# A change to a kernel

A Trainium2 kernel in raw Bass. Each change is traced through the code before it is run; then its result is given, and at the end why.

## The inputs

From the reference program:

~~~python
kernel_name = 'mk_adaln_d2_jaxref_r8_d7e0b1'
~~~

The reference program's inputs, by name, type and shape:

~~~text
L0_attn_x: float32 [1, 2048, 128]
L0_attn_W_q: float32 [128, 128]
L0_attn_W_dkv: float32 [128, 32]
L0_attn_W_uk: float32 [32, 128]
L0_attn_W_uv: float32 [32, 128]
L0_attn_W_o: float32 [128, 128]
L0_attn_ln_gamma: float32 [32]
L0_attn_ln_beta: float32 [32]
L0_ffn_Wr: float32 [8, 128]
L0_ffn_W1: float32 [8, 128, 512]
L0_ffn_W2: float32 [8, 512, 128]
L0_c: float32 [1, 128]
L0_wmod: float32 [128, 768]
L1_attn_Wq: float32 [16, 8, 8]
L1_attn_Wk: float32 [16, 8, 8]
L1_attn_Wv: float32 [16, 8, 8]
L1_attn_Wo: float32 [128, 128]
L1_ffn_gate_w: float32 [8, 128]
L1_ffn_expert_gate: float32 [8, 352, 128]
L1_ffn_expert_up: float32 [8, 352, 128]
L1_ffn_expert_down: float32 [8, 128, 352]
L1_ffn_shared_gate: float32 [352, 128]
L1_ffn_shared_up: float32 [352, 128]
L1_ffn_shared_down: float32 [128, 352]
L1_c: float32 [1, 128]
L1_wmod: float32 [128, 768]
~~~

## The kernel

This version passes the check below. Parts that the changes do not touch are left out, as marked.

~~~python
import numpy as np
import concourse.bass as bass
from concourse import mybir
from concourse.alu_op_type import AluOpType as ALU
from contextlib import ExitStack
F32 = mybir.dt.float32
BF = mybir.dt.bfloat16
U32 = mybir.dt.uint32
I32 = mybir.dt.int32
ACT = mybir.ActivationFunctionType
AX = mybir.AxisListType
P = 128
T = 2048
D = 128
H, HD = 16, 8
TILES = T // P
CH = 512
NC4 = T // CH
TPC = CH // P
LAT = 32
E8 = 8
FF0, FF1 = 512, 352
EPS = 1e-5
NEG = -1e30
SCALE = float(1 / np.sqrt(np.float32(HD)))
GH = 4
NG = H // GH
SHIFT0 = 96
MXBUF = 3
ROWS0 = 2 * T
RTILES1 = 2 * T // P + E8 - 1
ROWS1 = (RTILES1 + 1) * P
C_ID, C_MN, C_MT, C_UP, C_BD, C_I8, C_IT, C_TH, C_SL, C_W = 0, 128, 256, 384, 512, 640, 648, 688, 704, 736
ROW = D + 2
PACK = [("consts", C_W), ("wq0", D), ("wdkv", LAT), ("wo0", D), ("wo1", D), ("wr0", E8), ("wr1", E8), ("w1small", 3 * HD)]
W_PACK = sum(w for _, w in PACK)
W_MOD = 2 + 12 * D
UNITS = [(0, 0), (0, 1), (0, 2), (1, 1), (0, 3), (1, 2), (1, 3), (1, 0),
         (2, 2), (2, 3), (3, 3), (2, 1), (3, 1), (2, 0), (3, 0), (3, 2)]
STEPS = [(g, Q, kb) for g, Q in UNITS for kb in range(TPC * (Q + 1))]
NU, NST = len(UNITS), len(STEPS)
UNIT = [UNITS.index(s[:2]) for s in STEPS]
FIRST = [UNIT.index(u) for u in range(NU)] + [NST]
FIRST_UNIT = [min(u for u, x in enumerate(UNITS) if x[0] == g) for g in range(NG)]
LAST = [max(s for s, x in enumerate(STEPS) if x[0] == g) for g in range(NG)]
TURN_LAG = 3
def max_tiles(g, Q):
    return [(g, Q, j, qb, c) for qb in range(TPC) for j in range(GH) for c in range(Q + 1)]
def max_width(m):
    return CH if m[4] < m[1] else (m[3] + 1) * P
def step_off(s):
    return max(0, STEPS[s][2] * P - STEPS[s][1] * CH)
def schedule():
    base, due = [], []
    for u, (g, Q) in enumerate(UNITS):
        for m in max_tiles(g, Q):
            base.append(("max", m))
            if due and due[0][0] <= len(base):
                base.append(("turn", due.pop(0)[1]))
        due.append((len(base) + TURN_LAG, u))
    base += [("turn", u) for _, u in due]
    pe = dve = act = 0.0
    out, rot = [], []
    k = s = half = 0
    lat = 0.1
    ready = [1e9] * NU
    free = [0.0] * MXBUF
    last_max, exp_done = {}, [0.0, 0.0]
    loaded = [0.0, 45.0] + [1e9] * NG
    norms = []
    normed = [0] * NC4
    while k < len(base) or s < NST or norms:
        b = len(rot) % MXBUF
# ... lines 74 to 81 stand in the diff
                Q = UNITS[x][1]
                normed[Q] += 1
# ... lines 84 to 90 stand in the diff
        if k < len(base):
            kind, x = base[k]
            t_max = max(pe, free[b] + lat)
            if kind == "max":
                t_max = max(t_max, loaded[x[0]] if x[0] else (0.0, 5.0, 12.0, 12.0)[x[1]])
            else:
                t_max = max(t_max, last_max[x] + .6)
        if t_max <= t_step + 0.2 and k < len(base):
            pe = t_max
            if kind == "max":
                w = max_width(x)
                pe += w / 2400 + .003
                dve = max(dve, pe + lat + .1) + .075 + w * .00104
# ... lines 104 to 112 stand in the diff
        else:
            pe = t_step
            w = CH - step_off(s)
            pe += 2 * w / 2400 + (.09 if STEPS[s][2] >= TPC * STEPS[s][1] else 0)
            act = max(act, pe + lat + .1) + .19 + 2 * w * .000833
            exp_done[half] = act
            out.append(("scores", s, half))
            if half == 1:
                if s:
                    out.append(("av", s - 1))
                    pe += 4 * (CH - step_off(s - 1)) / 2400
                    if s - 1 in LAST:
                        loaded[LAST.index(s - 1) + 2] = pe + 26
                    if s in FIRST:
                        norms.append((pe + 3, "norm", UNIT[s] - 1))
                s += 1
                if s == NST:
                    out.append(("av", NST - 1))
                    norms.append((pe + 3, "norm", NU - 1))
            half ^= 1
# ... lines 133 to 138 stand in the diff
    def __init__(self, sem):
        self.sem, self.value = sem, 0
    def next(self, n=1):
        self.value += n
        return self.value
def open_first(nc, m, dram):
    with ExitStack() as ctx:
        sb = lambda n, s, d=F32: ctx.enter_context(nc.sbuf_tensor(n, s, d))
        free_q, free_k = (t[1][:].bitcast(F32).rearrange("p j t -> p (j t)") for t in (m.QS, m.KS))
        xn, hT = free_q[:, 0:T].rearrange("p (b d) -> p b d", d=D), free_q[:, T:2 * T]
        mod, sign = free_k[:, 0:W_MOD], free_k[:, W_MOD:W_MOD + 4 * D]
        cen, sq = (free_k[:, W_MOD + 8 * D + i * CH:W_MOD + 8 * D + (i + 1) * CH].rearrange("p (b l) -> p b l", l=LAT) for i in range(2))
        cosT, sinT = sb("cosT", [P, T]), sb("sinT", [P, T])
        scol, sbc = sb("scol", [P, 2]), sb("sbc", [P, 2, P])
        qf, res = ([sb(f"{k}{i}", [P, CH]) for i in range(2)] for k in ("qf", "res"))
        tmp = [sb(f"tmp{i}", [P, 2, CH]) for i in range(2)]
        latn, latT = sb("latn", [P, TILES, LAT]), sb("latT", [LAT, T])
        mean, a, root, y, t = (sb(f"lat_{k}", [P, TILES]) for k in ("mean", "a", "root", "y", "t"))
        ln = LayerNorm(nc, ctx, m, 0, xn)
        parts, bank = m.parts, m.bank
        steps = [(i, c) for i in range(2) for c in range(NC4)]
        NS = len(steps)
        wmod = lambda l, part: mod[:, 2 + (6 * l + part) * D:2 + (6 * l + part + 1) * D]
        mod_loaded, pack_loaded, tables, pool_set = (m.sem(n) for n in ("mod_loaded", "pack_loaded", "tables", "pool_set"))
        x_loaded = [m.sem(f"x_loaded{c}") for c in range(NC4)]
        silu_done, bc_done, cols_ready, rows_ready, rows_out = (m.sem(n) for n in ("silu_done", "bc_done", "cols_ready", "rows_ready", "rows_out"))
        gates, modc_ready, weights_ready = Count(m.sem("gates_chain")), Count(m.sem("modc_ready")), m.sem("weights_ready")
        names = "turned ht_ready lat_ready lat_var lat_root latn_ready latT_turned latT_ready v_ready v_out proj_ready proj_used cos_done hi_done r_done mid_done lo_done".split()
        qf_ready = [m.sem(f"pj_qf_ready{i}") for i in range(2)]
        (turned, ht_ready, lat_ready, lat_var, lat_root, latn_ready, latT_turned, latT_ready, v_ready, v_out, proj_ready,
         proj_used, cos_done, hi_done, r_done, mid_done, lo_done) = (m.sem("pj_" + k) for k in names)
        chain = m.pj_chain
        VBANK = (1, 2, 4, 3)
        product = lambda n: (bank[5], bank[7])[n % 2]
        rotated = lambda n: (bank[6], bank[0])[n % 2]
        cols = lambda c: slice(c * CH, (c + 1) * CH)
        def add_turned(eng, n):
            eng.wait_ge(cos_done, n + 1)
            eng.wait_ge(proj_used, n + 1)
            if n >= 2:
                eng.wait_ge(r_done, n - 1)
                eng.wait_ge(hi_done, n - 1)
            eng.tensor_tensor(qf[n % 2][:], tmp[n % 2][:, 0], tmp[n % 2][:, 1], ALU.add).then_inc(qf_ready[n % 2], 1)
        with nc.Block() as block:
            @block.sync
            def _(sp):
                sp.dma_start(mod, dram["mod"]).then_inc(mod_loaded, 16)
                for c in range(NC4):
                    sp.dma_start(m.x[:, 4 * c:4 * c + 4], dram["x"].rearrange("(b p) d -> p b d", p=P)[:, 4 * c:4 * c + 4]).then_inc(x_loaded[c], 16)
                sp.dma_start(m.pack[:], dram["pack"]).then_inc(pack_loaded, 16)
                sp.dma_start(m.lpack[:], dram["lpack"]).then_inc(pack_loaded, 16)
                for dst, key in ((cosT, "cos"), (sinT, "sin")):
                    sp.dma_start(dst[:], dram[key]).then_inc(tables, 16)
                sp.wait_ge(pool_set, 2)
                sp.dma_start(m.KS[0][SHIFT0:SHIFT0 + 2 * GH], dram["zo"]).then_inc(m.sem("ones_in0"), 16)
                for c in range(2):
                    sp.wait_ge(lo_done, c + 1)
                    store(sp, m, 0, dram, 0, cols(c), m.sem(f"q_stored{c}"))
                    sp.wait_ge(m.sem(f"q_stored{c}"), 16)
                    load_q(sp, m, 0, dram, 0, cols(c), m.sem(f"first_in{c}"))
                sp.wait_ge(lo_done, NC4)
                store(sp, m, 0, dram, 0, slice(T // 2, T), m.sem("q_stored2"))
                sp.wait_ge(lo_done, NC4 + 1)
                store(sp, m, 0, dram, 1, cols(0), m.sem("stored0"))
                sp.wait_ge(m.sem("stored0"), 16)
                load_k(sp, m, 0, dram, 0, cols(0), m.sem("first_in0"))
                sp.wait_ge(lo_done, NC4 + 2)
                store(sp, m, 0, dram, 1, cols(1), m.sem("stored1"))
                sp.wait_ge(m.sem("q_stored2"), 16)
                load_q(sp, m, 0, dram, 0, slice(T // 2, T), m.sem("first_in2"))
                sp.wait_ge(lo_done, NS)
                store(sp, m, 0, dram, 1, slice(T // 2, T), m.sem("stored2"))
            @block.tensor
            def _(pe):
                def turn(c):
                    if c >= 2:
                        pe.wait_ge(ht_ready, c - 1)
# ... lines 216 to 247 left out
                for l in range(2):
                    for i, part in enumerate((0, 1, 3, 4)):
# ... lines 250 to 252 left out
                turn(0)
                turn(1)
                latent(0)
                turn(2)
                latent(1)
                turn(3)
# ... lines 259 to 270 left out
                for c in range(NC4):
                    pe.wait_ge(latT_ready, c + 1)
                    heads(NC4 + c)
                    if c == 0:
                        pe.wait_ge(bc_done, 2)
                        for l in range(2):
                            for i, part in enumerate((2, 5)):
# ... lines 278 to 284 left out
            def _(act):
# ... lines 286 to 290 left out
                def hi(n):
                    i, c = steps[n]
                    act.wait_ge(qf_ready[n % 2], n // 2 + 1)
                    act.copy(parts[i][:, 0, cols(c)], qf[n % 2][:]).then_inc(hi_done, 1)
                def mid(n):
                    i, c = steps[n]
                    act.wait_ge(r_done, n + 1)
                    act.copy(parts[i][:, 1, cols(c)], res[n % 2][:]).then_inc(mid_done, 1)
# ... lines 299 to 302 left out
                def v_rows(c):
                    act.wait_ge(v_ready, c + 1)
                    act.copy(m.vall[:, c * TPC:(c + 1) * TPC], bank[VBANK[c]].rearrange("p (b d) -> p b d", d=D)).then_inc(v_out, 1)
# ... lines 306 to 329 left out
                for c in range(NC4):
                    split(NC4 + c)
                    if c == 1:
                        act.wait_ge(rows_ready, 1)
                        act.copy(m.gates[:].rearrange("p a d -> p (a d)"), bank[3]).then_inc(rows_out, 1)
# ... lines 335 to 338 left out
            def _(v):
# ... lines 340 to 379 left out
                v.memset(m.maskN[:, 0:CH - P], 0.).then_inc(weights_ready, 1)
                v.tensor_copy(m.maskN[:, CH - P:], m.consts[:, C_MN:C_MN + P]).then_inc(weights_ready, 1)
# ... lines 382 to 388 left out
                lat = bank[4].rearrange("p (b l) -> p b l", l=LAT)
                v.wait_ge(lat_ready, NC4)
                v.tensor_reduce(mean[:], lat, AX.X, ALU.add).then_inc(chain.sem, 1)
# ... lines 392 to 394 left out
                v.tensor_tensor(cen, lat, mean[:].unsqueeze(2).to_broadcast([P, TILES, LAT]), ALU.subtract).then_inc(chain.sem, 1)
# ... lines 396 to 425 left out
            def _(g):
                for z, rows in enumerate((m.KS[0], m.QS[0])):
# ... lines 428 to 452 left out
class LayerNorm:
    def __init__(self, nc, ctx, m, n, xn):
        self.xn, self.taken = xn, 0
        self.roots = (0, NC4, NC4 + 1, 2 * NC4 + 1)[n]
        sb = lambda name, s: ctx.enter_context(nc.sbuf_tensor(f"{name}_ln{n}", s, F32))
# ... lines 458 to 495 left out
def open_second(nc, m, dram):
    with ExitStack() as ctx:
        sb = lambda name, s, d=F32: ctx.enter_context(nc.sbuf_tensor(f"{name}_pj1", s, d))
        hT, xn, got = sb("hT", [P, T]), sb("xn", [P, TILES, D]), sb("got", [P, TILES, 2, D])
        res = [sb(f"res{i}", [P, CH]) for i in range(2)]
# ... lines 501 to 507 left out
        cols = lambda c: slice(c * CH, (c + 1) * CH)
        with nc.Block() as block:
# ... lines 510 to 525 left out
            def _(pe):
                def turn(c):
# ... lines 528 to 547 left out
                turn(0)
                for c in range(NC4):
                    heads(c)
                    if c + 1 < NC4:
                        turn(c + 1)
                    values(c)
            @block.scalar
            def _(act):
# ... lines 556 to 558 left out
                def hi(n):
                    i, c = steps[n]
                    act.wait_ge(proj_ready, n + 1)
                    act.copy(parts[i][:, 0, cols(c)], product(n)).then_inc(hi_done, 1)
                def mid(n):
                    i, c = steps[n]
                    act.wait_ge(r_done, n + 1)
                    act.copy(parts[i][:, 1, cols(c)], res[n % 2][:]).then_inc(mid_done, 1)
                def v_rows(c):
                    act.wait_ge(v_ready, c + 1)
                    act.copy(m.vall[:, c * TPC:(c + 1) * TPC], bank[2 + c % 2].rearrange("p (b d) -> p b d", d=D)).then_inc(v_out, 1)
# ... lines 570 to 608 left out
                    if c + 2 < NC4:
                        invert(c + 2)
                    residue(2 * c + 1)
            @block.gpsimd
            def _(g):
                for n, (i, c) in enumerate(steps):
                    g.wait_ge(mid_done, n + 1)
                    g.tensor_tensor(parts[i][:, 2, cols(c)], res[n % 2][:], parts[i][:, 1, cols(c)], ALU.subtract).then_inc(lo_done, 1)
Q_LOADS, K_LOADS = 9, 3
LOADS = 1 + Q_LOADS + K_LOADS
UNDER_WAY = 3
PER_SEM = [len(range(z, LOADS, UNDER_WAY)) for z in range(UNDER_WAY)]
def store(sp, m, L, dram, i, cols, done):
    dst = bass.AP(dram[f"{('q_parts', 'k_parts')[i]}{L}"].tensor, cols.start, [[T, P], [P * T, 3], [1, cols.stop - cols.start]])
    sp.dma_start(dst, m.parts[i][:, :, cols]).then_inc(done, 16)
def clear_shift(eng, m, dram, p, done):
    eng.dma_start(m.QS[p][SHIFT0:SHIFT0 + 2 * GH], bass.AP(dram["zrow"].tensor, 0, [[T, 2 * GH], [0, GH], [1, T]])).then_inc(done, 16)
def load_q(eng, m, L, dram, g, cols, done):
    for a in range(3):
        for b in range(3):
            r = (3 * a + b) * HD
            eng.dma_start(m.QS[g % 2][r:r + HD, :, cols], bass.AP(
                dram[f"q_parts{L}"].tensor, (a * P + g * GH) * T + cols.start,
                [[H * T, HD], [T, GH], [1, cols.stop - cols.start]])).then_inc(done, 16)
def load_k(eng, m, L, dram, g, cols, done):
    for a in range(3):
        r = 3 * a * HD
        eng.dma_start(m.KS[g % 2][r:r + 3 * HD, :, cols], bass.AP(
            dram[f"k_parts{L}"].tensor, g * GH * T + cols.start,
            [[H * T, 3 * HD], [T, GH], [1, cols.stop - cols.start]])).then_inc(done, 16)
def load_group(eng, m, L, dram, g, done, before):
    q, k = (dram[f"{n}_parts{L}"].tensor for n in "qk")
    moves = [(m.QS[g % 2][SHIFT0:SHIFT0 + 2 * GH], bass.AP(dram["zrow"].tensor, 0, [[T, 2 * GH], [0, GH], [1, T]]))]
    for a in range(3):
        for b in range(3):
            r = (3 * a + b) * HD
            moves.append((m.QS[g % 2][r:r + HD], bass.AP(q, (a * P + g * GH) * T, [[H * T, HD], [T, GH], [1, T]])))
    for a in range(3):
        r = 3 * a * HD
        moves.append((m.KS[g % 2][r:r + 3 * HD], bass.AP(k, g * GH * T, [[H * T, 3 * HD], [T, GH], [1, T]])))
    for n, (dst, src) in enumerate(moves):
        if n >= UNDER_WAY:
            eng.wait_ge(done[n % UNDER_WAY], 16 * (before * PER_SEM[n % UNDER_WAY] + n // UNDER_WAY))
        eng.dma_start(dst, src).then_inc(done[n % UNDER_WAY], 16)
def load_rows(sp, m, L, dram, got):
    for c in range(NC4):
        sp.dma_start(got[:, c * TPC:(c + 1) * TPC].rearrange("p b i d -> p b (i d)"),
                     dram[f"eo{L}"][0:2 * T].rearrange("(b p i) d -> p b (i d)", p=P, i=2)[:, c * TPC:(c + 1) * TPC]).then_inc(m.sem(f"rows_back{c}"), 16)
def add_rows(v, m, L, c, got):
    added = m.sem("cb_added")
    v.wait_ge(m.sem(f"rows_back{c}"), 16 * (L + 1))
    for i in range(2):
        xs = m.x[:, c * TPC:(c + 1) * TPC]
        v.tensor_tensor(xs, xs, got[:, c * TPC:(c + 1) * TPC, i], ALU.add).then_inc(added, 1)
        v.wait_ge(added, 2 * (L * NC4 + c) + i + 1)
def attention(nc, m, L, dram, weight_loads, ln):
    with ExitStack() as ctx:
        sb = lambda name, s, d=F32: ctx.enter_context(nc.sbuf_tensor(f"{name}_at{L}", s, d))
        QS, KS = m.QS, m.KS
        VS = m.VS
        probs = sb("probs", [P, 2, GH, CH])
        avs = sb("avs", [P, 2, CH])
        mxp = sb("mxp", [P, 4, GH * TPC, NC4])
        mx = sb("mx", [P, 4, GH * TPC])
        nsh = sb("nsh", [P, 4, TPC, 2 * GH], BF)
        shrow = sb("shrow", [2 * GH, 4, CH], BF)
        junk = sb("junk", [P, MXBUF, CH])
        att, attT, rec = sb("att", [P, TILES, H, HD]), sb("attT", [P, CH]), sb("rec", [P, 2, TPC, GH])
        st, mxb, avb = m.st, m.mxb, m.avb
        s_ = m.sem
        weights_in = s_("weights_in")
        kq_loaded = [[s_(f"kq_loaded{p}_{z}") for z in range(UNDER_WAY)] for p in range(2)]
        loads_before = lambda g: L * (1 + g % 2) + (g + 1) // 2 - 1
        v_copied = [s_(f"v_copied{p}") for p in range(2)]
        st_ready = [s_(f"st_ready{i}") for i in range(2)]
        exp_done = [s_(f"exp_done{i}") for i in range(2)]
# ... lines 685 to 691 stand in the diff
        first_count = [(Q_LOADS + K_LOADS) * (L + 1) + L * (z == 0) for z in range(3)]
        first_use = [min(u for u, x in enumerate(UNITS) if x[0] == 0 and x[1] >= z) for z in range(3)]
        pool_set = s_("pool_set")
        with nc.Block() as block:
            @block.sync
            def _(sp):
                for z, part in ((1, slice(CH, 2 * CH)), (2, slice(T // 2, T))):
                    sp.wait_ge(s_(f"stored{z}"), 16 * (1 + 2 * L))
                    if L:
                        load_q(sp, m, L, dram, 0, part, first_in[z])
                    load_k(sp, m, L, dram, 0, part, first_in[z])
                loads = list(weight_loads)
                for item in ORDER:
                    if item[0] == "rot" and ROT[item[1]][0] == "turn":
                        u = ROT[item[1]][1]
                        g, Q = UNITS[u]
                        sp.wait_ge(shift_row, UB + u + 1)
                        sp.dma_start(QS[g % 2][SHIFT0:SHIFT0 + 2 * GH, :, Q * CH:(Q + 1) * CH],
                                     shrow[:, u % 4, :].unsqueeze(1).to_broadcast([2 * GH, GH, CH])).then_inc(shift_set[u % 4], 16)
                        if u > 1:
                            for dst, src in loads[:2]:
                                sp.dma_start(dst, src).then_inc(weights_in, 16)
                            del loads[:2]
                sp.wait_ge(weights_in, 16 * m.weights_total)
            @block.gpsimd
            def _(g):
                def copy_values(gg):
                    p = gg % 2
                    g.tensor_copy(VS[p][:, :, :, 0:HD], m.vall[:, :, gg * GH * HD:(gg + 1) * GH * HD].rearrange(
                        "p b (h d) -> p b h d", d=HD)).then_inc(v_copied[p], 1)
                    g.wait_ge(v_copied[p], GB + gg // 2 + 1)
                g.wait_ge(s_("stored2"), 16 * (1 + 2 * L))
                copy_values(0)
                if L == 0:
                    for z, rows in enumerate((KS[1], QS[1])):
                        g.memset(rows[64:P].bitcast(F32), 0.).then_inc(pool_set, 1)
                        g.wait_ge(pool_set, 5 + z)
                    g.dma_start(KS[1][SHIFT0:SHIFT0 + 2 * GH], dram["zo"]).then_inc(s_("ones_in1"), 16)
                g.wait_ge(shift_set[0], 16 * (L * (NU // 4) + 1))
                load_group(g, m, L, dram, 1, kq_loaded[1], loads_before(1))
                if L == 0:
                    g.memset(VS[1][:], 0.).then_inc(pool_set, 1)
                    g.wait_ge(pool_set, 7)
                    g.memset(VS[1][:, :, :, HD:HD + 1], 1.).then_inc(pool_set, 1)
                    g.wait_ge(pool_set, 8)
                copy_values(1)
                for gg in range(2, NG):
                    g.wait_ge(av_done, 2 + SB + LAST[gg - 2] + 1)
                    load_group(g, m, L, dram, gg, kq_loaded[gg % 2], loads_before(gg))
                    copy_values(gg)
            @block.tensor
            def _(pe):
                if L == 0:
                    pe.sem_inc(av_done, 2)
# ... lines 746 to 752 stand in the diff
                        if (qb, j, c) == (0, 0, 0):
                            u = UNITS.index((gg, Q))
                            if gg == 0:
                                for z in range(3):
                                    if u == first_use[z]:
                                        pe.wait_ge(first_in[z], 16 * first_count[z])
                            elif u == FIRST_UNIT[gg]:
                                for z in range(UNDER_WAY):
                                    pe.wait_ge(kq_loaded[p][z], 16 * PER_SEM[z] * (loads_before(gg) + 1))
                            if L == 0 and u == FIRST_UNIT[gg] and gg < 2:
                                pe.wait_ge(s_(f"ones_in{gg}"), 16)
                        for z in range(0, P, 32):
                            mm = pe.matmul(buf[z:z + 32, 0:w], QS[p][:, j, (4 * Q + qb) * P + z:(4 * Q + qb) * P + z + 32],
                                           KS[p][:, j, c * CH:c * CH + w], start=True, stop=True, tile_position=(0, z), skip_group_check=True)
                        mm.then_inc(mx_ready, 1)
                    elif kind == "turn":
                        pe.wait_ge(shift_split, UB + x + 1)
                        for qb in range(TPC):
# ... lines 771 to 783 stand in the diff
                    else:
                        pe.wait_ge(av_free, UB + x + 1)
                        for qb in range(TPC):
                            mm = pe.transpose(buf[:, qb * P:(qb + 1) * P], avs[:, x % 2, qb * P:(qb + 1) * P], m.consts[:, C_ID:C_ID + P])
                        mm.then_inc(mx_ready, 1)
                def scores(s, half):
                    gg, Q, kb = STEPS[s]
                    p, off, diag = gg % 2, step_off(s), kb >= TPC * Q
                    if s:
                        pe.wait_ge(exp_done[half], SB + s)
                    for y in range(2):
                        j = 2 * half + y
                        for z in range(0, P, 32):
                            mm = pe.matmul(st[half][z:z + 32, y, off:CH], KS[p][:, j, kb * P + z:kb * P + z + 32],
                                           QS[p][:, j, Q * CH + off:(Q + 1) * CH], start=True, stop=True, tile_position=(0, z), skip_group_check=True)
                        if diag:
                            for z in range(0, P, 32):
                                mm = pe.matmul(st[half][z:z + 32, y, off:off + P], m.identb[:, z:z + 32], m.maskTb[:],
                                               start=False, stop=True, tile_position=(0, z), skip_group_check=True)
                    mm.then_inc(st_ready[half], 1)
                def values(s):
                    gg, Q, kb = STEPS[s]
                    u, p, off = UNIT[s], gg % 2, step_off(s)
                    if kb == 0:
                        pe.wait_ge(v_copied[p], GB + gg // 2 + 1)
                        if u:
                            pe.wait_ge(av_free, UB + u)
                    for half in range(2):
                        pe.wait_ge(exp_done[half], SB + s + 1)
                    for j in range(GH):
                        mm = pe.matmul(avb[32 * j:32 * j + 32, off:CH], VS[p][:, kb, j, :], probs[:, s % 2, j, off:CH],
                                       start=kb == 0, stop=kb == TPC * Q + 3, tile_position=(0, 32 * j), skip_group_check=True)
                    mm.then_inc(av_done, 1)
                for item in ORDER:
                    if item[0] == "rot":
                        rotate(item[1])
                    elif item[0] == "av":
                        values(item[1])
                    else:
                        _, s, half = item
                        if STEPS[s][2] == 0 and half == 0:
                            u = UNIT[s]
                            pe.wait_ge(shift_set[u % 4], 16 * (L * (NU // 4) + u // 4 + 1))
                        scores(s, half)
            @block.scalar
            def _(act):
                def evacuate(u):
                    act.wait_ge(av_done, 2 + SB + FIRST[u + 1])
# ... lines 832 to 852 stand in the diff
                        g, Q, j, qb, c = x
                        u, w = UNITS.index((g, Q)), max_width(x)
                        dst = mxp[:, u % 4, qb * GH + j, c:c + 1]
                        if c < Q:
                            ins = v.tensor_reduce(dst, buf[:, 0:w], AX.X, ALU.max)
                        else:
                            ins = v.tensor_tensor_reduce(junk[:, k % MXBUF, 0:w], buf[:, 0:w], m.maskN[:, CH - w:], 1.0, -3e38,
# ... lines 860 to 884 stand in the diff
                        sums = buf[:].rearrange("p (q j c) -> p q j c", j=GH, c=32)
                        v.reciprocal(rec[:, x % 2], sums[:, :, :, HD]).then_inc(rec_ready, 1)
                        v.wait_ge(rec_ready, UB + x + 1)
                        v.tensor_tensor(att[:, TPC * Q:TPC * Q + TPC, GH * g:GH * g + GH], sums[:, :, :, 0:HD],
                                        rec[:, x % 2].unsqueeze(3).to_broadcast([P, TPC, GH, HD]), ALU.mult).then_inc(mx_free, 1)
def route(nc, m, L, dram, ln):
    with ExitStack() as ctx:
        sb = lambda name, s, d=F32: ctx.enter_context(nc.sbuf_tensor(f"{name}_rt{L}", s, d))
        hT = m.hT
        S3 = [P, TILES, E8]
        val, eq, cand, sel2, oh1, oh2, both = (sb(k, S3) for k in "val eq cand sel2 oh1 oh2 both".split())
        m1, m2, ix, sm, dif, ex, pf = (sb(k, [P, TILES]) for k in "m1 m2 ix sm dif ex pf".split())
        tot, run = sb("tot", [P, E8, TILES]), sb("run", [P, E8, TILES])
        rank = sb("rank", S3)
        npad, cmp, endt, texp = sb("npad", [P, E8]), sb("cmp", [P, E8, TILES]), sb("endt", [P, E8]), sb("texp", [P, 40])
        zero8, ones = sb("zero8", [P, P]), sb("ones", [P, P])
        xn = m.rows[:, 0, :, 0:D]
        ln.xn = xn
        second_copied = m.sem("rt_second")
        grid = sb("grid", [P, 40, E8])
        turned, ht_ready, logits_ready, counted = (m.sem("rt_" + n) for n in "turned ht logits counted".split())
        both_ready, exp_in, exp_out, pos_ready = (m.sem("rt_" + n) for n in "both exp_in exp_out pos".split())
        k = m.rt_chain
        s4 = L * NC4
        C = m.consts
        iota = C[:, C_I8:C_I8 + E8].unsqueeze(1).to_broadcast(S3)
        bc = lambda a: a.unsqueeze(2).to_broadcast(S3)
        f2 = lambda a: a.rearrange("p b e -> p (b e)")
        with nc.Block() as block:
            @block.tensor
            def _(pe):
                def turn(c):
                    ln.wait_chunk(pe, c)
                    for t4 in range(TPC):
                        mm = pe.transpose(m.bank[c][:, t4 * P:(t4 + 1) * P], xn[:, c * TPC + t4], C[:, C_ID:C_ID + P])
                    mm.then_inc(turned, 1)
                turn(0)
                for c in range(NC4):
                    if c + 1 < NC4:
                        turn(c + 1)
                    pe.wait_ge(ht_ready, s4 + c + 1)
                    for b in range(c * TPC, (c + 1) * TPC):
                        mm = pe.matmul(m.bank[4][:, b * E8:(b + 1) * E8], hT[:, b * P:(b + 1) * P], m.wr[L], start=True, stop=True)
                mm.then_inc(logits_ready, 1)
                pe.wait_ge(both_ready, 2 * L + 2)
                pe.matmul(m.bank[5][:, 0:P], C[:, C_UP:C_UP + P], f2(both[:]), start=True, stop=True)
                pe.matmul(m.bank[6][:, 0:P], ones[:], f2(both[:]), start=True, stop=True).then_inc(counted, 1)
            @block.scalar
            def _(act):
                ln.take_root(act)
                for c in range(NC4):
                    act.wait_ge(turned, s4 + c + 1)
                    act.activation(hT[:, c * CH:(c + 1) * CH], m.bank[c][:], ACT.Identity, bias=m.modc[:, 4 * L + 2:4 * L + 3],
                                   scale=m.modc[:, 4 * L + 3:4 * L + 4]).then_inc(ht_ready, 1)
                act.wait_ge(exp_in, L + 1)
                if L == 0:
                    act.activation(ex[:], dif[:], ACT.Exp).then_inc(exp_out, 1)
                else:
                    act.activation(f2(val[:]), f2(val[:]), ACT.Exp).then_inc(exp_out, 1)
                for c in range(NC4):
                    ln.wait_chunk(act, c)
                    act.copy(m.rows[:, 1, c * TPC:(c + 1) * TPC, 0:D], xn[:, c * TPC:(c + 1) * TPC]).then_inc(second_copied, 1)
            @block.vector
            def _(v):
                v.tensor_copy(m.rows[:, :, :, D], C[:, C_SL:C_SL + 2 * TILES].rearrange("p (i b) -> p i b", i=2)).then_inc(m.sem("rt_slots"), 1)
                ln.invert(v)
                for c in range(NC4):
                    ln.normalise(v, c)
                v.memset(ones[:], 1.).then_inc(both_ready, 1)
                v.memset(zero8[:], 0.).then_inc(k.sem, 1)
                v.wait_ge(logits_ready, L + 1)
                v.tensor_copy(f2(val[:]), m.bank[4][:, 0:P]).then_inc(k.sem, 1)
                v.wait_ge(k.sem, k.next(2))
                if L == 1:
                    v.tensor_reduce(m1[:], val[:], AX.X, ALU.max).then_inc(k.sem, 1)
                    v.wait_ge(k.sem, k.next())
                    v.tensor_tensor(val[:], val[:], bc(m1[:]), ALU.subtract).then_inc(exp_in, 2 - L)
# ... lines 962 to 1036 left out
                for i, oh in enumerate((oh1, oh2)):
# ... lines 1038 to 1057 left out
def experts0(nc, m, dram, w1, w2):
    with ExitStack() as ctx:
        sb = lambda name, s, d=F32: ctx.enter_context(nc.sbuf_tensor(f"{name}_f0", s, d))
        rows = [sb(f"rows{i}", [P, TPC, ROW]) for i in range(4)]
        slot = [sb(f"slot{i}", [P, TPC], U32) for i in range(2)]
        hT = [sb(f"hTf{i}", [P, CH]) for i in range(2)]
        hid = [sb(f"hid{i}", [P, TPC, CH]) for i in range(2)]
# ... lines 1065 to 1067 left out
        FB = FF0 // P
        bank = m.bank
        view = lambda t, e: t.rearrange("(b p) d -> p b d", p=P)[:, e * TPC:(e + 1) * TPC]
        with nc.Block() as block:
# ... lines 1072 to 1093 left out
            def _(pe):
                def turn(e):
# ... lines 1096 to 1099 left out
                turn(0)
                for e in range(E8):
                    pe.wait_ge(ht_ready, e + 1)
                    for f in range(FB):
                        if e:
                            pe.wait_ge(hid_ready, (e - 1) * FB + f + 1)
                        pe.matmul(bank[2 + f][:], w1[:, e, f * P:(f + 1) * P], hT[e % 2][:], start=True, stop=True).then_inc(up_ready, 1)
                    if e + 1 < E8:
                        turn(e + 1)
                    if e >= 2:
                        pe.wait_ge(eo_ready, (e - 1) * TPC)
                    for t4 in range(TPC):
                        for f in range(FB):
                            if t4 == 0:
                                pe.wait_ge(hid_ready, e * FB + f + 1)
                            mm = pe.matmul(bank[6 + e % 2][:, t4 * P:(t4 + 1) * P], hid[e % 2][:, f, t4 * P:(t4 + 1) * P], w2[:, e * FB + f],
                                           start=f == 0, stop=f == FB - 1)
                    mm.then_inc(down_ready, 1)
            @block.scalar
            def _(act):
# ... lines 1120 to 1123 left out
                for e in range(E8):
                    for f in range(FB):
                        if e >= 2 and f == 0:
                            act.wait_ge(down_ready, e - 1)
                        act.wait_ge(up_ready, e * FB + f + 1)
# ... lines 1129 to 1141 left out
def shared_expert(nc, m, dram, gw, uw, dw):
    with ExitStack() as ctx:
        sb = lambda name, s, d=F32: ctx.enter_context(nc.sbuf_tensor(f"{name}_sh", s, d))
        sg = [sb(f"sg{i}", [P, CH]) for i in range(2)]
        hid = [sb(f"hid{i}", [P, 3, CH]) for i in range(2)]
# ... lines 1147 to 1149 left out
        with nc.Block() as block:
# ... lines 1151 to 1154 left out
            def _(pe):
                def down(c):
# ... lines 1157 to 1159 left out
                    for t4 in range(TPC):
                        for f, (o, w) in enumerate(BLOCKS1):
# ... lines 1162 to 1164 left out
                for c in range(NC4):
                    for f, (o, w) in enumerate(BLOCKS1):
# ... lines 1167 to 1169 left out
                        for z, wt in enumerate((gw, uw)):
                            mm = pe.matmul(bank[2 * (n % 2) + z][0:w], wt[:, S, o:o + w], m.hT[:, c * CH:(c + 1) * CH], start=True, stop=True)
# ... lines 1172 to 1203 left out
def experts1(nc, m, dram, gw, uw, dw):
    with ExitStack() as ctx:
        sb = lambda name, s, d=F32: ctx.enter_context(nc.sbuf_tensor(f"{name}_f1", s, d))
# ... lines 1207 to 1220 left out
        with nc.Block() as block:
# ... lines 1222 to 1244 left out
            def _(g):
                def meta(z, q, reused=True):
# ... lines 1247 to 1249 left out
                    g.sem_inc(passed, 1)
                    g.tensor_copy(slot[z][:], rows[z][:, D:D + 1]).then_inc(slot_ready, 1)
                    g.tensor_copy(weight[z][:], rows[z][:, D + 1:D + 2]).then_inc(weight_ready, 1)
                def store(n, z):
                    g.wait_ge(slot_ready, n + 1)
                    g.wait_ge(eo_ready, n + 1)
                    g.sem_inc(passed, 1)
# ... lines 1257 to 1277 left out
            def _(pe):
                expert = lambda n: pe.value_load(m.tile_expert[0:1, bass.ds(n, 1)], min_val=0, max_val=E8 - 1)
                def turn(z, q):
# ... lines 1281 to 1287 left out
                def turn_hidden(n, z, later=True):
# ... lines 1289 to 1291 left out
                    for f, (o, w) in enumerate(BLOCKS1):
                        mm = pe.transpose(X[z % 2][0:w, (f + 1) * P:(f + 2) * P], hid[z % 2][:, o:o + w], ident)
                    mm.then_inc(hid_turned, 1)
                def down(n, z, reused=True):
# ... lines 1296 to 1299 left out
                    for f, (o, w) in enumerate(BLOCKS1):
                        mm = pe.matmul(O[z % 2][:, 0:P], hidT[z % 2][0:w, f], dw[0:w, bass.ds(e, 1), f], start=f == 0, stop=f == 2)
                    mm.then_inc(down_ready, 1)
                turn(0, 0)
                turn(1, 0)
                gate_up(0, 0)
                for n in range(1, 5):
                    turn((n + 1) % 4, (n + 1) // 4)
# ... lines 1308 to 1311 left out
                with pe.Fori(1, Q4 - 1) as i:
                    for z in range(1, 5):
                        turn((z + 1) % 4, i + (z + 1) // 4)
# ... lines 1315 to 1317 left out
                for n in range(4 * Q4 - 3, N):
                    if n + 1 < N:
                        turn((n + 1) % 4, (n + 1) // 4)
# ... lines 1321 to 1396 left out
class Memory:
    def __init__(self, nc, ctx):
        sb = lambda n, s, d=F32: ctx.enter_context(nc.sbuf_tensor(n, s, d))
# ... lines 1400 to 1402 left out
        self.QS = [sb(f"qs{p}", [P, GH, T], BF) for p in range(2)]
        self.KS = [sb(f"ks{p}", [P, GH, T], BF) for p in range(2)]
        self.VS = [sb(f"vs{p}", [P, TILES, GH, 32]) for p in range(2)]
        self.weights = sb("weights", [P, max(2 * E8 * FF0, (E8 + 1) * (2 * FF1 + 3 * D))])
        self.parts = [self.weights[:, 3 * i * T // 2:3 * (i + 1) * T // 2].bitcast(BF).rearrange("p (a t) -> p a t", a=3) for i in range(2)]
# ... lines 1408 to 1416 left out
        self.identb, self.maskTb, self.maskN = sb("identb", [P, P], BF), sb("maskTb", [P, P], BF), sb("maskN", [P, CH])
# ... lines 1418 to 1421 left out
        self.st = [ctx.enter_context(nc.psum_tensor(f"st{i}", [P, 2, CH], F32)) for i in range(2)]
        self.mxb = [ctx.enter_context(nc.psum_tensor(f"mx{i}", [P, CH], F32)) for i in range(MXBUF)]
        self.avb = ctx.enter_context(nc.psum_tensor("av", [P, CH], F32))
        self.bank = [self.st[0][:, 0], self.st[0][:, 1], self.st[1][:, 0], self.st[1][:, 1]] + [b[:] for b in self.mxb] + [self.avb[:]]
# ... lines 1426 to 1431 left out
def adaln_two_layers(nc, *aps):
    dram = dict(zip(INPUTS, aps))
    out = aps[-1]
    for L in range(2):
        for key in ("q_parts", "k_parts"):
            dram[f"{key}{L}"] = nc.dram_tensor(f"{key}{L}", [3 * P, T], BF).ap()
# ... lines 1438 to 1442 left out
        for L in range(2):
# ... lines 1444 to 1471 left out
def layout(i):
# ... lines 1473 to 1486 left out
    half = HD // 2
    inv = (np.float32(1.0) / np.float32(10000.0) ** (np.arange(half, dtype=np.float32) / np.float32(half))).astype(np.float32)
    ang = (np.arange(T, dtype=np.float32)[None, :] * inv[:, None]).astype(np.float32)
    ones = np.zeros((2 * GH, GH, T), np.dtype("bfloat16"))
    for j in range(GH):
# ... lines 1492 to 1499 left out
    return {
        "x": a["L0_attn_x"][0], "cos": by_row(np.cos(ang)), "sin": by_row(np.sin(ang)),
        "zo": ones, "zrow": np.zeros((2 * GH, T), np.dtype("bfloat16")), "pad": pad,
# ... lines 1503 to 1509 left out
def kernel(**inputs):
# ... lines 1511 to 1515 left out
    for name in INPUTS:
        a = np.ascontiguousarray(laid[name])
        arrays[f"in_{name}_dram"] = a
        args.append(nc.dram_tensor(f"in_{name}_dram", a.shape, mybir.dt.from_np(a.dtype), kind="ExternalInput").ap())
    args.append(nc.dram_tensor("out_0_dram", (1, T, D), F32, kind="ExternalOutput").ap())
# ... lines 1521 to 1523 left out
~~~

## The check

Each version is built for the chip and then run in the instruction-level simulator with its race detector on. The run must end, and the outputs must be finite and agree with the reference within bounds. A version can fail by a data race, a semaphore race, a deadlock, NaN or inf, wrong values, a read of memory that it has not written, or a refusal by the build. The simulator fills memory that was never written with NaN and refuses most reads of bytes that still belong to an earlier tile. The race detector takes semaphore waits and drains, with what follows from them, as order. Queue order serves between TensorE's matmuls and transposes, except in the row-tile case below; on another engine it does not order a compute instruction's write after an earlier compute instruction's read, whatever the distance. It also counts as data races, when nothing orders them, two engines on one PSUM bank and 32-partition quadrant, reads included; two matmuls from different row tiles of one tiling mode into one bank and quadrant; and two Pool instructions in which different Q7 cores both read or both write the same 16 partitions, the cores being counted from each operand's start partition. A wait on an engine's compute instruction covers its earlier compute instructions. Most reads of SBUF or PSUM bytes last written under another tensor's name are refused, padding included.

## Change 1, to the kernel above

~~~diff
--- before.py
+++ after.py
@@ -74,8 +74,10 @@
         if norms and norms[0][0] <= pe or (k == len(base) and s == NST):
             _, kind, x = norms.pop(0)
             pe = max(pe, free[b] + lat) + (.9 if kind == "out" else .4)
-            dve = max(dve, pe + lat) + {"norm": .5, "attT": .6, "out": 2.5}[kind]
-            free[b] = dve
+            if kind == "attT":
+                act = free[b] = max(act, pe + lat + .1) + .6
+            else:
+                dve = free[b] = max(dve, pe + lat) + {"norm": .5, "out": 2.5}[kind]
             out.append(("rot", len(rot)))
             rot.append((kind, x))
             if kind == "norm":
@@ -84,7 +86,7 @@
                 if normed[Q] == NG:
                     norms.append((dve + 4, "attT", Q))
             elif kind == "attT":
-                norms.append((dve + 4, "out", x))
+                norms.append((act + 4, "out", x))
             continue
         t_step = max(pe, ready[UNIT[s]], exp_done[half] + lat) if s < NST and ready[UNIT[s]] < 1e8 else 1e9
         t_max = 1e9
@@ -104,9 +106,9 @@
                 last_max[UNITS.index(x[:2])] = dve
             else:
                 pe += .22
-                dve = max(dve, pe + lat) + .6
-                ready[x] = dve + 2.4
-            free[b] = dve
+                act = max(act, pe + lat + .1) + .6
+                ready[x] = act + 2.4
+            free[b] = dve if kind == "max" else act
             out.append(("rot", len(rot)))
             rot.append((kind, x))
             k += 1
@@ -133,6 +135,8 @@
     return out, rot, pe
 ORDER, ROT, _ = schedule()
 NROT = len(ROT)
+ON_ACT = ("turn", "attT")
+FREED = {who: [sum((x[0] in ON_ACT) == who for x in ROT[:k]) for k in range(NROT + 1)] for who in (False, True)}
 ATTT_AT = {x: k for k, (kind, x) in enumerate(ROT) if kind == "attT"}
 NORM_AT = {x: k for k, (kind, x) in enumerate(ROT) if kind == "norm"}
 class Count:
@@ -685,7 +689,13 @@
         shift_set = [s_(f"shift_set{u}") for u in range(4)]
         (av_done, av_free, max_final, hi_split, mx_ready, mx_free, shift_split, shift_row) = (s_(n) for n in (
             "av_done", "av_free", "max_final", "hi_split", "mx_ready", "mx_free", "shift_split", "shift_row"))
-        rec_ready = s_("rec_ready")
+        rec_ready, act_free = s_("rec_ready"), s_("act_free")
+        FB, AB = L * FREED[False][NROT], L * FREED[True][NROT]
+        def wait_freed(eng, k):
+            if FREED[False][k]:
+                eng.wait_ge(mx_free, FB + FREED[False][k])
+            if FREED[True][k]:
+                eng.wait_ge(act_free, AB + FREED[True][k])
         RB, SB, UB = L * NROT, L * NST, L * NU
         GB = L * NG // 2
         first_in = [s_(f"first_in{z}") for z in range(3)]
@@ -746,7 +756,8 @@
                 def rotate(k):
                     kind, x = ROT[k]
                     buf = mxb[k % MXBUF]
-                    pe.wait_ge(mx_free, RB + k + 1)
+                    if k >= MXBUF:
+                        wait_freed(pe, k - MXBUF + 1)
                     if kind == "max":
                         gg, Q, j, qb, c = x
                         p, w = gg % 2, max_width(x)
@@ -771,13 +782,13 @@
                             mm = pe.transpose(buf[:].bitcast(BF)[0:2 * GH, qb * P:(qb + 1) * P], nsh[:, x % 4, qb, :], m.identb[:])
                         mm.then_inc(mx_ready, 1)
                     elif kind == "attT":
-                        pe.wait_ge(mx_free, RB + max(NORM_AT[u] for u in range(NU) if UNITS[u][1] == x) + 1 + MXBUF)
+                        wait_freed(pe, max(NORM_AT[u] for u in range(NU) if UNITS[u][1] == x) + 1)
                         for qb in range(TPC):
                             mm = pe.transpose(buf[:, qb * P:(qb + 1) * P], att[:, x * TPC + qb].rearrange("p h d -> p (h d)"),
                                               m.consts[:, C_ID:C_ID + P])
                         mm.then_inc(mx_ready, 1)
                     elif kind == "out":
-                        pe.wait_ge(mx_free, RB + ATTT_AT[x] + 1 + MXBUF)
+                        wait_freed(pe, ATTT_AT[x] + 1)
                         for qb in range(TPC):
                             mm = pe.matmul(buf[:, qb * P:(qb + 1) * P], attT[:, qb * P:(qb + 1) * P], m.wo[L], start=True, stop=True)
                         mm.then_inc(mx_ready, 1)
@@ -832,21 +843,35 @@
                     if u >= 2:
                         act.wait_ge(mx_ready, RB + NORM_AT[u - 2] + 1)
                     act.copy(avs[:, u % 2, :], avb[:]).then_inc(av_free, 1)
-                for s, (g, Q, kb) in enumerate(STEPS):
-                    off = step_off(s)
-                    act.wait_ge(av_done, SB + s + 1)
-                    for half in range(2):
+                for item in ORDER:
+                    if item[0] == "rot" and ROT[item[1]][0] in ON_ACT:
+                        kind, x = ROT[item[1]]
+                        buf = mxb[item[1] % MXBUF]
+                        act.wait_ge(mx_ready, RB + item[1] + 1)
+                        if kind == "attT":
+                            act.copy(attT[:], buf[:]).then_inc(act_free, 1)
+                            continue
+                        if x >= 4:
+                            act.wait_ge(shift_set[x % 4], 16 * (L * (NU // 4) + x // 4))
+                        act.copy(shrow[:, x % 4, :], buf[:].bitcast(BF)[0:2 * GH, 0:CH]).then_inc(shift_row, 1)
+                        act.wait_ge(shift_row, UB + x + 1)
+                        act.sem_inc(act_free, 1)
+                    elif item[0] == "scores":
+                        _, s, half = item
+                        off = step_off(s)
+                        if half == 0:
+                            act.wait_ge(av_done, SB + s + 1)
                         act.wait_ge(st_ready[half], SB + s + 1)
                         act.activation(probs[:, s % 2, 2 * half:2 * half + 2, off:CH], st[half][:, :, off:CH], ACT.Exp,
                                        scale=SCALE).then_inc(exp_done[half], 1)
-                    if kb == 0 and s:
-                        evacuate(UNIT[s] - 1)
+                        if half == 1 and STEPS[s][2] == 0 and s:
+                            evacuate(UNIT[s] - 1)
                 evacuate(NU - 1)
             @block.vector
             def _(v):
-                if L == 0:
-                    v.sem_inc(mx_free, MXBUF)
                 for k, (kind, x) in enumerate(ROT):
+                    if kind in ON_ACT:
+                        continue
                     buf = mxb[k % MXBUF]
                     v.wait_ge(mx_ready, RB + k + 1)
                     if kind == "max":
@@ -860,25 +885,17 @@
                                                          ALU.add, ALU.max, dst)
                         ins.then_inc(mx_free, 1)
                         if (j, qb, c) == (GH - 1, TPC - 1, Q):
-                            v.wait_ge(mx_free, RB + k + 1 + MXBUF)
+                            v.wait_ge(mx_free, FB + FREED[False][k + 1])
                             v.tensor_reduce(mx[:, u % 4, :], mxp[:, u % 4, :, 0:Q + 1], AX.X, ALU.max, negate=True).then_inc(max_final, 1)
                             v.wait_ge(max_final, UB + u + 1)
                             ns = nsh[:, u % 4].rearrange("p q (j s) -> p (q j) s", s=2)
                             v.tensor_copy(ns[:, :, 0], mx[:, u % 4, :]).then_inc(hi_split, 1)
                             v.wait_ge(hi_split, UB + u + 1)
                             v.tensor_tensor(ns[:, :, 1], mx[:, u % 4, :], ns[:, :, 0], ALU.subtract).then_inc(shift_split, 1)
-                    elif kind == "turn":
-                        if x >= 4:
-                            v.wait_ge(shift_set[x % 4], 16 * (L * (NU // 4) + x // 4))
-                        v.tensor_copy(shrow[:, x % 4, :], buf[:].bitcast(BF)[0:2 * GH, 0:CH]).then_inc(shift_row, 1)
-                        v.wait_ge(shift_row, UB + x + 1)
-                        v.sem_inc(mx_free, 1)
-                    elif kind == "attT":
-                        v.tensor_copy(attT[:], buf[:]).then_inc(mx_free, 1)
                     elif kind == "out":
                         xs = m.x[:, x * TPC:(x + 1) * TPC].rearrange("p b d -> p (b d)")
                         v.tensor_tensor(xs, xs, buf[:], ALU.add).then_inc(mx_free, 1)
-                        v.wait_ge(mx_free, RB + k + 1 + MXBUF)
+                        v.wait_ge(mx_free, FB + FREED[False][k + 1])
                         ln.stats(v, x)
                     else:
                         g, Q = UNITS[x]
~~~

### Trace

1. The diff in order.
 - schedule(), norms branch: "attT" charges `act`; `free[b]` comes from `act`; "out" becomes due at `act + 4`. ORDER and ROT may shift.
 - schedule(), turn branch: `ready[x]` and `free[b]` come from `act`.
 - New `ON_ACT` and `FREED`, prefix counts over ROT.
 - New semaphore `act_free`, bases `FB` and `AB`, helper `wait_freed`.
 - PE `rotate`: waits on `mx_free` become `wait_freed`, absent for k < 3; attT and out waits likewise.
 - ACT: its loop follows ORDER and takes the copies into `shrow` and `attT` from mxb.
 - DVE: skips those kinds; the initial `sem_inc(mx_free, MXBUF)` goes; two self-waits are recounted.

2. Counts. `FREED[who][k]` counts the rotations below k on one side. DVE raises `mx_free` once per max, norm and out: `ins.then_inc(mx_free, 1)`, the final multiply, and the out addition. ACT raises `act_free` once per attT (on the copy) and once per turn (`act.sem_inc(act_free, 1)`). With L = 1 the bases are exactly layer 0's totals. Every removed +3 offset (`+ MXBUF`) belonged to the removed initial increment, so `FB + FREED[False][k + 1]` is the count including rotation k itself. The counts agree.

3. Does PE overwrite a bank still being read? Rotation 3 calls `wait_freed(pe, 1)`: rotation 0 is a max tile, so `mx_free` >= FB+1, and bank 0 is free. A middle k waits for all rotations below k-2, thus k-3, the last user of `mxb[k % 3]`, whichever engine read it. The last k is the same. If k-3 is a turn, the ACT copy raises `shift_row`, ACT waits `shift_row, UB + x + 1`, and only then executes the sequencer increment. That closes the danger the Trainium skill's PSUM page gives for an increment not attached to the producer. For k < 3 in layer 0 the old initial 3 let PE through at once, too. In layer 1 the old wait for k = 0 asked for NROT+1 counts, only about layer-0 rotations; it said nothing of the banks' later users in routing, experts or the second projection. What separates those is the end of the Blocks, which are untouched. No protection of those later users is lost.

4. Are `act_free`'s increments ordered among themselves? An attT copy followed by a turn: the turn's wait on its own later copy covers the earlier one before `sem_inc`. A turn followed by attT: the sequencer increment comes before the copy issues. Each semaphore has one engine raising it. `shift_row` moves whole from DVE to ACT, still one producer.

5. RAW on `att` and `attT`. attT waits `wait_freed(pe, max(NORM_AT...) + 1)`, which holds the last norm of that Q in the `mx_free` part. out waits `ATTT_AT[x] + 1`, which holds the ACT copy in the `act_free` part. Both follow.

6. WAR on the single `attT` buffer: could attT x' come before out x in ROT? `norms` is FIFO. The Q's finish at units 10 (Q3), 12 (Q1), 14 (Q0), 15 (Q2). The closest pair is Q1 and Q0: attT 0 would have to be queued before out 1, meaning norm 14 queued before norm 12 is popped. Norm 12 falls due 3 after step FIRST[13]; norm 14 is queued after units 13 and 14, each about 5.8 of ACT time (2.09+1.66+1.23+.81). Norm 12 is popped near +3, attT 1 near +8, and norm 14 arrives near +12. So out 1 is queued first, and PE's order plus `mx_ready` protects the buffer. Moving 0.6 from DVE to ACT does not bridge that gap. Ahead of norm 12, out 3 falls due about 14 after norm 10 was queued, and norm 12 is queued about 28 after, so the head does not block.

7. DVE-local reuse after losing the turn visits. `nsh[:, u % 4]` and `mx[:, u % 4]`: PE's turn of u-4 waits `shift_split`, and DVE's later `v.wait_ge(mx_ready, RB + k + 1)` at unit u's last tile lies after that turn in PE order; it covers both the PE read and the DVE subtract. `junk[:, k % MXBUF]`: k's matmul waited for k-3's `mx_free`, so write after write is ordered. `mxp` is released by the `max_final` wait. `rec[:, x % 2]` needs norms x-2 and x three rotations apart or otherwise chained. The tail runs about norm 11, norm 12, attT 1, norm 13, out 1, norm 14, and attT 1 itself waits for norm 12. These hold.

8. `shrow` on ACT: for x >= 4 ACT waits `shift_set[x % 4]` >= 16*(4L + x//4), the DMA of x-4. With L=0, x=4 gives 16; x=15 gives 48. SP issues DMA x only after `shift_row` x+1, itself after that wait, so two DMAs on one semaphore do not overlap. PE's shift wait is met only by the intended ones.

9. Deadlock: does ACT ever wait on something PE reaches only past ACT?
 - Turn: PE's turn needs `shift_split` from DVE, whose tiles are earlier in ORDER, and freed banks of earlier rotations. PE's earlier items need `exp_done` of earlier score items, which ACT has already issued.
 - scores(s,0): ACT needs `av_done` SB+s+1, i.e. av s-2 given the initial 2, emitted after scores(s-1,1).
 - evacuate at scores(s,1): needs av s-1, the next ORDER entry after scores(s,1), with no rotation between.
 - PE norm u is queued after scores(FIRST[u+1],1), by which point ACT evacuates u before any later rotation.
 - evacuate(u) needs norm u-2, queued back at FIRST[u-1] and due 3 later, two units before. Evacuate 14 needs norm 12, popped near +3 of unit 13, long before FIRST[15]. Evacuate 15 needs norm 13, before the end.
 - scores with kb = 0: PE needs the DMA of turn u; `ready[u]` puts that turn earlier in ORDER, so ACT and SP both reach it.
 No cycle.

10. Other ACT hazards. `avs` still waits NORM_AT[u-2]. `probs`: the `av_done` wait stands before half 0 and also serves half 1. Groups' loads on Pool still hang on `av_done` and `shift_set[0]`.

11. Legality. ScalarE reads PSUM in any dtype at element alignment (the Trainium skill, PSUM page), so the bf16 view `[0:8, 0:512]` into `shrow` is legal; the four 128-column transposes write exactly those 1024 bytes per partition. `attT` is [128,512] from a [128,512] fp32 bank. Copy already runs on ACT. One semaphore is added; the total cannot be formed. No tile grows.

12. Names: `ON_ACT`, `FREED` follow `NROT`; `x[0]` is the kind. In schedule() `act` is set before its use in `norms.append((act + 4, ...))`.

13. Weighing. No fault was found. The riskiest new access is ACT's read of `mxb` during a turn against PE's third following rotation; it closes with `act.wait_ge(shift_row, UB + x + 1)` before `sem_inc`, and `wait_freed(pe, k - MXBUF + 1)`. What remains uncertain is the hand-estimated rotation order at the tail. The forecast is that the version passes.

Verdict before the run: it passes the check (chance of passing: 88 in 100).

### Result

The version deadlocked.

~~~text
DeadlockException: Deadlock detected!
simulate(): machine quiescent with 26 timeline(s) still parked — deadlock:
  core 0 I-10730: parked on SemWait { wait: SyncWait { sync_type: semaphore, id: 173, ant_name: Some("mx_ready"), wait_mode: sem_ge_imm, wait_value: Some(679), wait_reg: None }, receive_overhead_ns: 8 }
  core 0 I-12218: parked on SemWait { wait: SyncWait { sync_type: semaphore, id: 173, ant_name: Some("mx_ready"), wait_mode: sem_ge_imm, wait_value: Some(678), wait_reg: None }, receive_overhead_ns: 7 }
  core 0 I-12248: parked on SemWait { wait: SyncWait { sync_type: semaphore, id: 97, ant_name: Some("barrier_Pool_Activation_PE_DVE_SP_release"), wait_mode: sem_ge_imm, wait_value: Some(1), wait_reg: None }, receive_overhead_ns: 0 }
[cut]
~~~

## Trying a fix

ROT has 640 max tiles, 16 turns, 16 norms, 4 attT and 4 out: 680 rotations. The last unit is `(3, 2)`, so norm 15, attT 2 and out 2 are rotations 677, 678 and 679. With `RB` 0, the wait for 679 is ACT's for attT 2, and the wait for 678 is DVE's for norm 15; the message is cut and prints no PE wait. PE's norm 15 waits `av_free` >= 16, which only `evacuate(NU - 1)` supplies. The new ACT loop runs all of `ORDER`, attT 2 included, before that call. A repair must evacuate after the last scores and before norm 15. The item `("av", NST - 1)` marks that place. Earlier units evacuate inside their scores item, before their norm is queued, so they need no mend.

~~~diff
--- before.py
+++ after.py
@@ -867,5 +867,6 @@
                         if half == 1 and STEPS[s][2] == 0 and s:
                             evacuate(UNIT[s] - 1)
-                evacuate(NU - 1)
+                    elif item == ("av", NST - 1):
+                        evacuate(NU - 1)
             @block.vector
             def _(v):
~~~

ACT raises the sixteenth `av_free` before it waits for attT 2. That evacuation needs the last `values`, whose `exp_done` counts ACT has already issued, and norm 13, due early in unit 14. PE then runs norm 15, DVE frees it, and attT 2 and out 2 follow. No count changes, since `av_free` still rises once per unit. The remaining risk is a race or a layer 1 fault that the stop in layer 0 hid. Chance of passing: 86 in 100.

The patched version passed the check.

The pass confirms the cause: with the last evacuation inside the loop, both layers run to the end with no race reported, so the stop in layer 0 hid no second fault that the check finds. The patched version was not run on a chip. The patch cures the fault and gives up nothing: the call keeps its waits and its count and now stands before attT 2 in ACT's queue, and ACT keeps both copies. No other printed place needs mending.

## Why change 1 failed

The deciding rule comes from the code: an engine's queue blocked on a wait cannot reach its own later increment. Before the change, the call after the loop was safe because ACT waited for no turn or attT in that loop; DVE made those copies. A chip would hang too (not run).

The trace in hindsight. Step 9 went wrong. It states "PE norm u is queued after scores(FIRST[u+1],1), by which point ACT evacuates u before any later rotation". For u = 15, `FIRST[16]` is NST and no such scores item exists; the last norm is appended under `if s == NST`. The step then closed the last evacuation with "Evacuate 15 needs norm 13, before the end", testing what the call waits for but never who waits for the call. Its list has no entry for ACT's new wait on attT, and so its "No cycle" is false.

The changed ACT block shows the clue on paper: `evacuate(NU - 1)` stands as context after the loop, while the loop contains the `if kind == "attT"` copy. The condition `if normed[Q] == NG:` shows which norm that last copy has to follow.

The counting in steps 2 and 3 stands, and the patched version keeps it. Step 13 named the `mxb` reuse as riskiest; it was not the fault.

To carry over. When an engine's loop takes over work from another engine, check each call left after the loop: list who waits for its increment, and whether an item inside the loop waits on that engine. Run the last unit by hand, since the general index may name an item that does not exist.
